# A change to a kernel

A Trainium2 kernel in raw Bass. Each change is traced through the code before it is run; then its result is given, and at the end why.

## The inputs

The reference program's inputs, by name, type and shape:

~~~text
x: float32 [32, 256, 256]
ctx_1024: float32 [32, 256, 256]
itok_Bx1xSx1_0_63: int32 [32, 1, 256, 1]
L0_attn_Wq: float32 [256, 1024]
L0_attn_Wk: float32 [256, 256]
L0_attn_Wv: float32 [256, 256]
L0_attn_Wo: float32 [1024, 256]
L0_xattn_ln_q_w: float32 [256]
L0_xattn_ln_q_b: float32 [256]
L0_xattn_w_q: float32 [256, 256]
L0_xattn_b_q: float32 [256]
L0_xattn_ln_k_w: float32 [256]
L0_xattn_ln_k_b: float32 [256]
L0_xattn_w_k: float32 [256, 256]
L0_xattn_b_k: float32 [256]
L0_xattn_ln_v_w: float32 [256]
L0_xattn_ln_v_b: float32 [256]
L0_xattn_w_v: float32 [256, 256]
L0_xattn_b_v: float32 [256]
L0_xattn_ln_o_w: float32 [256]
L0_xattn_ln_o_b: float32 [256]
L0_xattn_w_o: float32 [256, 256]
L0_xattn_b_o: float32 [256]
L0_ffn_w_gate: float32 [1024, 256]
L0_ffn_w_up: float32 [1024, 256]
L0_ffn_w_down: float32 [256, 1024]
~~~

## The kernel

This version passes the check below. Parts that the changes do not touch are left out, as marked.

~~~python
from contextlib import ExitStack
import numpy as np
import concourse.bass as bass
from concourse import mybir
ALU = mybir.AluOpType
ACT = mybir.ActivationFunctionType
F32 = mybir.dt.float32
BF16 = mybir.dt.bfloat16
F32R = mybir.dt.float32r
I32 = mybir.dt.int32
AX_X = mybir.AxisListType.X
P = 128
B, L, D = 32, 256, 256
TT = L // P
KT = D // P
H, KV, HD = 16, 4, 64
PAIRS = H // 2
XH, XD = 16, 16
WIN = 64
XT = 4
INNER = 1024
IC = INNER // P
MAGIC = 12582912.0
BIG = 1.0e30
EPS = 1e-5
SLOTS = 4
FACTOR = (1.0, 2.0 ** -1, 2.0 ** -4, 2.0 ** -5)
HEAD_ORDER = [8 * (j // 4) + j % 4 + 4 * c for j in range(PAIRS) for c in range(2)]
HALVES = [XD * h + d for h in range(XH) for d in (*range(0, XD, 2), *range(1, XD, 2))]
COUNT = dict(
# ... lines 31 to 36 left out
    SX_mm=4, sx_neg=32, px_exp=8, TX_mm=8, pTx_ready=8, OX_mm=2, ox_ready=2, BX_mm=2, sx_recip=2, o_ready=2,
    o_st=2, o_mv=2, o_eps=1, o_rstd=1, NO_mm=1, noT_hi=1, noT_ready=1, PO_mm=1, y2_ready=1,
    f_st=2, f_mv=2, f_eps=1, f_neg=1, f_rstd=1, f_bias=1, x2_ready=1,
    quant_x=4, xs_ready=1, xs_tanh=1, xq_shift=1, xq_ready=1, XQ_mm=1, xqT_ready=1, G_mm=4, tanh_ready=4, gate_ready=4, U_mm=4, h_ready=4,
    quant_h=8, hs_ready=2, hq_shift=2, hq_ready=2, HT_mm=2, hqT_ready=2, D_mm=2, y3_ready=2,
    z_st=2, z_mv=2, z_eps=1, z_neg=1, z_rstd=1, z_bias=1, out_ready=1, w_mean=1,
)
BANKS = dict(K=3, V=3, Q=3, kT=4, qT=4, O=4, W=4, T=2, TX=3, G=5, U=6, NX=7, QX=7, QXT=7, KV=7, KXT=7, OX=7, BX=7,
             NO=7, PO=7, XQ=7, HT=7, D=7)
SCORES = (0, 1)
XSCORES = (5, 6)
LAST_BANKS = {("KV", 0): 0, ("KV", 1): 1, ("KXT",): 0, ("NX",): 4, ("QX",): 2, ("QXT",): 4, ("OX", 0): 2, ("OX", 1): 2, ("BX", 0): 0, ("BX", 1): 1,
              ("NO",): 2, ("PO",): 4, ("HT", 0): 7, ("HT", 1): 4, ("D", 0): 2, ("D", 1): 3}
LAST_BANKS.update({("TX", s, e): 3 + e for s in range(4) for e in range(2)})
LAST_BANKS.update({(kind, n): (5, 6, 0, 1)[2 * (n % 2) + (kind == "U")] for kind in "GU" for n in range(4)})
LAST_XSCORES = (0, 1)
RAW = 8
BODY = {
    "sp": [
        (2, 'load_cell'), (3, 'load_vs'), (2, 'load_ctxT'), (3, 'fill_kx'), (2, 'load_xtok'), (2, 'load_ctx'),
        (0, 'load_xT'), (4, 'store'),
    ],
    "pe": [
        (4, 'HT', 1), (1, 'S', 0), (1, 'qT', 1), (3, 'TX', 3, 0), (4, 'D', 1), (3, 'TX', 3, 1), (2, 'T', 15), (1, 'S', 1),
        (3, 'OX', 1), (1, 'Q', 0, 2), (3, 'BX', 0), (2, 'O', 3), (1, 'T', 0), (3, 'BX', 1), (1, 'Q', 1, 2), (3, 'NO'),
# ... lines 62 to 99 left out
HEAD = {
# ... lines 101 to 226 left out
TAIL = {
# ... lines 228 to 232 left out
    "pe": [
        (28, 'HT', 1), (31, 'S', 0), (31, 'qT', 1), (29, 'TX', 3, 0), (28, 'D', 1), (29, 'TX', 3, 1), (30, 'T', 15),
        (31, 'S', 1), (29, 'OX', 1), (31, 'Q', 0, 2), (29, 'BX', 0), (30, 'O', 3), (31, 'T', 0), (29, 'BX', 1),
        (31, 'Q', 1, 2), (29, 'NO'), (31, 'T', 1), (31, 'S', 2), (29, 'PO'), (30, 'W', 1), (30, 'KV', 0), (31, 'qT', 2),
        (31, 'T', 2), (31, 'V'), (30, 'KV', 1), (31, 'T', 3), (31, 'S', 3), (31, 'O', 0), (29, 'XQ'), (31, 'T', 4),
        (30, 'NX'), (31, 'T', 5), (31, 'S', 4), (29, 'G', 0), (29, 'U', 0), (30, 'QX'), (31, 'qT', 3), (29, 'G', 1),
        (29, 'U', 1), (31, 'T', 6), (30, 'KXT'), (29, 'G', 2), (31, 'T', 7), (31, 'S', 5), (29, 'U', 2), (31, 'O', 1),
        (31, 'T', 8), (29, 'G', 3), (29, 'U', 3), (30, 'QXT'), (31, 'T', 9), (31, 'S', 6), (30, 'SX', 0), (31, 'W', 0),
        (31, 'T', 10), (30, 'TX', 0, 0), (30, 'SX', 1), (30, 'TX', 0, 1), (31, 'T', 11), (31, 'S', 7), (30, 'TX', 1, 0),
        (30, 'SX', 2), (31, 'O', 2), (30, 'TX', 1, 1), (29, 'HT', 0), (30, 'SX', 3), (30, 'OX', 0), (30, 'TX', 2, 0),
        (31, 'T', 12), (29, 'D', 0), (30, 'TX', 2, 1), (29, 'HT', 1), (30, 'TX', 3, 0), (29, 'D', 1), (30, 'TX', 3, 1),
        (30, 'OX', 1), (31, 'KV', 0), (31, 'T', 13), (30, 'BX', 0), (31, 'T', 14), (31, 'KV', 1), (30, 'BX', 1),
        (31, 'T', 15), (30, 'NO'), (31, 'O', 3), (30, 'PO'), (31, 'KXT'), (31, 'W', 1), (31, 'fill', 3, 5), (30, 'XQ'),
        (31, 'NX'), (31, 'fill', 3, 6), (30, 'G', 0), (30, 'U', 0), (31, 'QX'), (30, 'G', 1), (31, 'fill', 3, 12),
        (31, 'QXT'), (30, 'U', 1), (31, 'fill', 3, 3), (31, 'SX', 0), (31, 'fill', 2, 12), (31, 'SX', 1), (31, 'TX', 0, 0),
        (31, 'TX', 0, 1), (30, 'G', 2), (30, 'U', 2), (31, 'SX', 2), (31, 'TX', 1, 0), (31, 'TX', 1, 1), (30, 'G', 3),
        (30, 'U', 3), (31, 'SX', 3), (31, 'OX', 0), (31, 'TX', 2, 0), (31, 'TX', 2, 1), (31, 'fill', 7, 4), (31, 'TX', 3, 0),
        (31, 'TX', 3, 1), (31, 'OX', 1), (30, 'HT', 0), (31, 'BX', 0), (31, 'BX', 1), (31, 'fill', 5, 4), (31, 'NO'),
        (30, 'D', 0), (30, 'HT', 1), (31, 'PO'), (30, 'D', 1), (31, 'fill', 5, 42), (31, 'XQ'), (31, 'fill', 3, 2),
        (31, 'G', 0), (31, 'U', 0), (31, 'G', 1), (31, 'U', 1), (31, 'fill', 3, 8), (31, 'G', 2), (31, 'U', 2),
        (31, 'fill', 3, 8), (31, 'G', 3), (31, 'U', 3), (31, 'fill', 3, 16), (31, 'HT', 0), (31, 'fill', 3, 8), (31, 'D', 0),
        (31, 'fill', 3, 8), (31, 'HT', 1), (31, 'fill', 5, 4), (31, 'D', 1),
    ],
    "dve": [
        (29, 'SX', 3), (30, 'CS'), (28, 'D', 0), (30, 'R', 15), (31, 'kT'), (28, 'HT', 1), (31, 'S', 0), (30, 'mask'),
        (28, 'D', 1), (28, 'ZS'), (31, 'qT', 1), (31, 'R', 0), (31, 'R', 1), (31, 'S', 1), (31, 'R', 2), (29, 'BX', 0),
        (31, 'Q', 0, 2), (29, 'BX', 1), (29, 'OS'), (30, 'O', 3), (29, 'NO'), (31, 'S', 2), (31, 'Q', 1, 2), (29, 'PO'),
        (29, 'FS'), (30, 'W', 1), (31, 'R', 3), (31, 'R', 4), (31, 'R', 5), (30, 'KV', 0), (29, 'QN'), (31, 'qT', 2),
        (29, 'QC'), (30, 'KV', 1), (31, 'S', 3), (31, 'R', 6), (29, 'XQ'), (30, 'YS'), (31, 'O', 0), (30, 'NX'),
        (31, 'R', 7), (31, 'S', 4), (29, 'U', 0), (30, 'QX'), (29, 'U', 1), (31, 'qT', 3), (30, 'KXT'), (31, 'R', 8),
        (31, 'R', 9), (29, 'HS', 0), (29, 'U', 2), (31, 'S', 5), (30, 'QXT'), (29, 'U', 3), (31, 'O', 1), (31, 'S', 6),
        (31, 'R', 10), (31, 'R', 11), (31, 'R', 12), (30, 'SX', 0), (31, 'W', 0), (29, 'HS', 1), (30, 'SX', 1), (31, 'S', 7),
        (29, 'HC', 0), (30, 'SX', 2), (29, 'HT', 0), (29, 'HC', 1), (31, 'R', 13), (31, 'R', 14), (31, 'R', 15),
        (30, 'SX', 3), (31, 'CS'), (29, 'D', 0), (29, 'HT', 1), (29, 'D', 1), (29, 'ZS'), (31, 'mask'), (31, 'O', 2),
        (31, 'KV', 0), (30, 'BX', 0), (30, 'BX', 1), (31, 'KV', 1), (30, 'OS'), (30, 'NO'), (31, 'O', 3), (30, 'PO'),
        (30, 'FS'), (31, 'KXT'), (30, 'QN'), (30, 'QC'), (31, 'W', 1), (31, 'YS'), (30, 'XQ'), (31, 'NX'), (30, 'U', 0),
        (31, 'QX'), (31, 'QXT'), (30, 'U', 1), (31, 'SX', 0), (30, 'HS', 0), (31, 'SX', 1), (31, 'TX', 0, 1), (30, 'U', 2),
        (31, 'SX', 2), (31, 'TX', 1, 1), (30, 'U', 3), (31, 'SX', 3), (31, 'TX', 2, 1), (30, 'HC', 0), (30, 'HS', 1),
        (31, 'TX', 3, 1), (30, 'HT', 0), (31, 'BX', 0), (31, 'BX', 1), (31, 'OS'), (30, 'HC', 1), (31, 'NO'), (30, 'D', 0),
        (30, 'HT', 1), (31, 'PO'), (31, 'FS'), (30, 'D', 1), (30, 'ZS'), (31, 'X2'), (31, 'QN'), (31, 'QC'), (31, 'XQ'),
        (31, 'U', 0), (31, 'U', 1), (31, 'HS', 0), (31, 'U', 2), (31, 'U', 3), (31, 'HC', 0), (31, 'HS', 1), (31, 'HT', 0),
        (31, 'HC', 1), (31, 'D', 0), (31, 'HT', 1), (31, 'D', 1), (31, 'ZS'), (31, 'out'),
    ],
    "act": [
        (29, 'TX', 1, 1), (29, 'SX', 2), (29, 'OX', 0), (29, 'TX', 2, 0), (30, 'T', 13), (31, 'kT'), (29, 'TX', 2, 1),
        (29, 'SX', 3), (29, 'TX', 3, 0), (30, 'T', 14), (31, 'qT', 1), (29, 'TX', 3, 1), (31, 'S', 0), (29, 'OX', 1),
        (30, 'T', 15), (31, 'S', 1), (31, 'Q', 0, 2), (30, 'O', 3), (31, 'T', 0), (28, 'out'), (29, 'NO'), (31, 'Q', 1, 2),
        (31, 'T', 1), (31, 'S', 2), (29, 'X2'), (31, 'qT', 2), (31, 'V'), (31, 'T', 2), (31, 'T', 3), (31, 'S', 3),
        (31, 'O', 0), (31, 'T', 4), (30, 'NX'), (29, 'G', 0), (31, 'T', 5), (31, 'S', 4), (29, 'G', 1), (31, 'qT', 3),
        (31, 'T', 6), (31, 'C'), (29, 'G', 2), (31, 'T', 7), (31, 'O', 1), (31, 'T', 8), (29, 'G', 3), (31, 'S', 5),
        (31, 'T', 9), (31, 'S', 6), (30, 'SX', 0), (30, 'TX', 0, 0), (31, 'T', 10), (30, 'TX', 0, 1), (30, 'SX', 1),
        (31, 'T', 11), (30, 'TX', 1, 0), (31, 'S', 7), (30, 'TX', 1, 1), (30, 'SX', 2), (30, 'OX', 0), (30, 'TX', 2, 0),
        (30, 'SX', 3), (30, 'TX', 2, 1), (30, 'TX', 3, 0), (30, 'TX', 3, 1), (31, 'O', 2), (31, 'T', 12), (30, 'OX', 1),
        (31, 'T', 13), (31, 'T', 14), (31, 'T', 15), (30, 'NO'), (31, 'O', 3), (29, 'out'), (30, 'X2'), (31, 'NX'),
        (30, 'G', 0), (30, 'G', 1), (31, 'SX', 0), (31, 'TX', 0, 0), (31, 'SX', 1), (30, 'G', 2), (31, 'TX', 1, 0),
        (31, 'SX', 2), (30, 'G', 3), (31, 'OX', 0), (31, 'TX', 2, 0), (31, 'SX', 3), (31, 'TX', 3, 0), (31, 'OX', 1),
        (31, 'NO'), (30, 'out'), (31, 'G', 0), (31, 'G', 1), (31, 'G', 2), (31, 'G', 3),
    ],
    "pool": [
        (30, 'R', 11), (30, 'R', 12), (28, 'HS', 1), (30, 'R', 13), (30, 'R', 14), (30, 'C'), (30, 'R', 15), (31, 'R', 0),
        (31, 'R', 1), (31, 'R', 2), (28, 'ZS'), (30, 'CS'), (31, 'Q', 0, 2), (29, 'OS'), (31, 'Q', 1, 2), (29, 'FS'),
        (31, 'R', 3), (31, 'R', 4), (31, 'R', 5), (29, 'QN'), (31, 'R', 6), (30, 'YS'), (30, 'KV', 1), (30, 'X1'),
        (31, 'R', 7), (31, 'R', 8), (31, 'R', 9), (30, 'QX'), (31, 'R', 10), (31, 'R', 11), (31, 'C'), (29, 'HS', 0),
        (29, 'HS', 1), (31, 'R', 12), (31, 'R', 13), (31, 'R', 14), (31, 'R', 15), (31, 'CS'), (29, 'ZS'), (30, 'OS'),
        (31, 'KV', 1), (30, 'FS'), (30, 'QN'), (31, 'YS'), (31, 'X1'), (30, 'HS', 0), (30, 'HS', 1), (31, 'OS'), (31, 'FS'),
        (30, 'ZS'), (31, 'HS', 0), (31, 'ZS'),
    ],
}
P_WIDE, P_BIAS, P_CENTRED, P_CROSSED, PRE_DVE = 4, 14, 38, 43, 56
EMPTIED = {
# ... lines 303 to 322 left out
def home(batch, kind, *args):
    return LAST_BANKS.get((kind, *args), BANKS.get(kind)) if batch == B - 1 else BANKS.get(kind)
def xscores(batch):
    return LAST_XSCORES if batch == B - 1 else XSCORES
def holds(batch, kind, args, bank):
    if kind in ("SX", "S"):
        return bank in (xscores(batch) if kind == "SX" else SCORES)
    return bank == (RAW if kind in ("load_xT", "load_ctxT") else home(batch, kind, *args))
FILL = max(x[0] for steps in BODY.values() for x in steps) + 1
def order(engine):
    return HEAD[engine] + [(it - lag, *step) for it in range(FILL, B) for lag, *step in BODY[engine]] + TAIL[engine]
def freed(sem, bank, steps, n):
    for batch, *step in reversed(steps[:n]):
        if holds(batch, step[0], step[1:], bank) or (step == ["prep", 5] and bank == 7):
            if batch == B - 1 and step[0] == "TX":
                _, s, e = step
                return (sem["pTx_last"], s + 1) if e else (sem["pTx_ready"], batch * COUNT["pTx_ready"] + s + 1)
            name, k = EMPTIED[tuple(step)]
            return sem[name], batch * COUNT[name] + k + 1
    return sem["begun"], 1
def build(nc, a, out):
    with ExitStack() as ctx:
        def sb(name, shape, dt=F32):
            return ctx.enter_context(nc.sbuf_tensor(name, shape, dt))
        sem = {name: ctx.enter_context(nc.semaphore(name)) for name in COUNT}
        sem["pTx_last"] = ctx.enter_context(nc.semaphore("pTx_last"))
        sem["begun"] = ctx.enter_context(nc.semaphore("begun"))
        first_loaded = [ctx.enter_context(nc.semaphore(f"first{i}_loaded")) for i in range(3)]
        tables_loaded = [ctx.enter_context(nc.semaphore(f"{n}_loaded")) for n in ("rope", "alibi")]
        gb_loaded = ctx.enter_context(nc.semaphore("gb_loaded"))
        w_split = ctx.enter_context(nc.semaphore("w_split"))
        w_rounded = ctx.enter_context(nc.semaphore("w_rounded"))
        crossed_rounded = ctx.enter_context(nc.semaphore("crossed_rounded"))
        w_sums = ctx.enter_context(nc.semaphore("w_sums"))
        later_loaded = [ctx.enter_context(nc.semaphore(f"{n}_loaded")) for n in ("crossed", "wo", "ternary")]
        pool_consts = ctx.enter_context(nc.semaphore("pool_consts"))
        pre_dve = ctx.enter_context(nc.semaphore("pre_dve"))
        waits_passed = ctx.enter_context(nc.semaphore("waits_passed"))
        pre_pe = ctx.enter_context(nc.semaphore("pre_pe"))
        wo_split = ctx.enter_context(nc.semaphore("wo_split"))
        kx_cleared = ctx.enter_context(nc.semaphore("kx_cleared"))
        psum = [ctx.enter_context(nc.psum_tensor(f"bank{i}", [P, 512], F32)) for i in range(8)]
        def at(name, batch, k=0):
            count = batch * COUNT[name] + k + 1
            return (sem[name], count) if count > 0 else (sem["begun"], 1)
        def landed(name, batch):
            return at(name, batch, COUNT[name] - 1)
        QKV = (2 * KV + H) * HD
# ... lines 371 to 397 left out
        wk1 = sb("wk1", [P, 3])
# ... lines 399 to 413 left out
        qtok = sb("qtok", [P, TT, 8 * HD])
# ... lines 415 to 434 left out
        qx_tok = sb("qx_tok", [P, TT, D])
        kx_tok = sb("kx_tok", [P, TT, D])
        ctxt = kx_tok
        q_sin = sb("q_sin", [P, TT, D])
# ... lines 439 to 455 left out
        ax = sb("ax", [P, 6, TT])
# ... lines 457 to 504 left out
        POOL_CONSTS = 8
        block = ctx.enter_context(nc.Block())
        @block.sync
        def _(sp):
            def one(ap, b):
                return ap[bass.ds(b, 1)]
            def run(steps):
                for place, (b, *step) in enumerate(steps):
# ... lines 513 to 567 left out
                    elif kind == "store":
                        sp.wait_ge(*at("out_ready", b))
                        sp.dma_start(one(out_dram, b).rearrange("a p t d -> (a p) t d"), (x2_last if b == B - 1 else y3[:])).then_inc(sem["stored"], 16)
            run(order("sp"))
            sp.wait_ge(*landed("stored", B - 1))
        @block.tensor
        def _(pe):
            mm = nc.tensor.matmul
            def transposes(bank, blocks):
                for n, src in enumerate(blocks):
                    last = nc.tensor.transpose(bank[:, n * P:(n + 1) * P], src, ident[:])
                return last
            def transposes16(bank, blocks):
                for n, src in enumerate(blocks):
                    last = nc.tensor.transpose(bank[:].bitcast(BF16)[:, n * P:(n + 1) * P], src, ident16[:])
                return last
            def project(n, t, to, cols):
                parts = ((x_hi, w_hi), (x_lo, w_hi), (x_hi, w_lo))
                for i in range(KT * 3):
                    k, (xs, ws) = i // 3, parts[i % 3]
                    last = mm(to, xs[:, k, t * P:(t + 1) * P], ws[:, k, cols], start=i == 0, stop=i == KT * 3 - 1)
                return last
            def by_token(bank, xs, ws):
                parts = ((xs[0], ws[0]), (xs[1], ws[0]), (xs[0], ws[1]))
                for t in range(TT):
                    for i in range(KT * 3):
                        k, (x, w) = i // 3, parts[i % 3]
                        last = mm(bank[:, t * D:(t + 1) * D], x[:, k, t * P:(t + 1) * P], w[:, k, :], start=i == 0, stop=i == KT * 3 - 1)
                return last
# ... lines 597 to 623 left out
            def run(steps):
                for place, (b, *step) in enumerate(steps):
# ... lines 626 to 723 left out
                    elif kind == "QXT":
                        pe.wait_ge(*at("qx_rot", b))
                        pe.wait_ge(*freed(sem, bank, steps, place))
                        transposes(psum[bank], [qx_tok[:, t, k * P:(k + 1) * P] for k in range(KT) for t in range(TT)])\
# ... lines 728 to 742 left out
                    elif kind == "SX":
# ... lines 744 to 755 left out
                        else:
                            pe.sem_inc(waits_passed, 1)
                            for i in range(2):
                                for r in range(2):
# ... lines 760 to 800 left out
                    elif kind == "XQ":
                        pe.wait_ge(*at("xq_ready", b))
                        pe.wait_ge(*freed(sem, bank, steps, place))
                        transposes16(psum[bank], [xq[:, t, k * P:(k + 1) * P] for k in range(KT) for t in range(TT)])\
# ... lines 805 to 840 left out
        def _(dve):
            v = nc.vector
            def prepare(n):
# ... lines 844 to 858 left out
                elif n == 2:
                    for m in range(2):
                        for t in range(TT):
                            rows = qk_bias[:, m, :].rearrange("p (h d) -> p h d", h=XH)
                            dst = tok_bias[m][:, t, :].rearrange("p (h d) -> p h d", h=XH)
                            sines = sin_bias[m][:, t, :].rearrange("p (h d) -> p h d", h=XH)
                            v.tensor_tensor(dst, rows, ropex[:, m, 0, t:t + 1, :].to_broadcast([P, XH, XD]), ALU.mult).then_inc(pre_dve, 1)
                            for i in range(2):
                                v.tensor_tensor(sines[:, :, i * 8:(i + 1) * 8], rows[:, :, (1 - i) * 8:(2 - i) * 8],
                                                ropex[:, m, 1, t:t + 1, i * 8:(i + 1) * 8].to_broadcast([P, XH, 8]), ALU.mult).then_inc(pre_dve, 1)
                elif n == 3:
                    dve.wait_ge(pre_dve, P_BIAS + 12)
# ... lines 871 to 900 left out
            def ternary(m):
                done = P_CROSSED + 4 + 3 * m
                v.tensor_scalar(stage[m], stage[m], wrec[:, m:m + 1], MAGIC, ALU.mult, ALU.add).then_inc(pre_dve, 1)
                dve.wait_ge(pre_dve, done + 1)
                v.tensor_scalar(stage[m], stage[m], MAGIC, 1.0, ALU.subtract, ALU.min).then_inc(pre_dve, 1)
                dve.wait_ge(pre_dve, done + 2)
                v.tensor_scalar((wg16, wu16, wd16)[m][:].rearrange("p k n -> p (k n)"), stage[m], -1.0, None, ALU.max).then_inc(pre_dve, 1)
                dve.wait_ge(pre_dve, done + 3)
            def run(steps):
                for place, (b, *step) in enumerate(steps):
# ... lines 911 to 955 left out
                    elif kind == "S":
                        p, = args
                        dve.wait_ge(*at("S_mm", b, p))
                        dve.sem_inc(waits_passed, 1)
                        for q in range(2):
                            for c in range(2):
# ... lines 962 to 986 left out
                    elif kind == "YS":
# ... lines 988 to 990 left out
                        dve.wait_ge(*at("y_st", b, 1))
                        dve.sem_inc(waits_passed, 1)
                        for t in range(TT):
                            v.bn_aggr(y_mv[:, t, :], y_bn[:, t, :]).then_inc(sem["y_mv"], 1)
                    elif kind == "NX":
                        dve.wait_ge(*at("yT_hi", b))
                        v.tensor_tensor(yT_lo[:], bank[:].rearrange("p (k n) -> p k n", k=KT), yT_hi[:].bitcast(F32), ALU.subtract)\
                            .then_inc(sem["yT_ready"], 1)
                    elif kind == "NO":
                        dve.wait_ge(*at("noT_hi", b))
                        v.tensor_tensor(noT_lo[:], bank[:].rearrange("p (k n) -> p k n", k=KT), noT_hi[:].bitcast(F32), ALU.subtract)\
                            .then_inc(sem["noT_ready"], 1)
                    elif kind == "QX":
                        dve.wait_ge(*at("o_st", b - 1, 1))
                        dve.wait_ge(*at("xq_ready", b - 1))
                        dve.wait_ge(*at("y_rstd", b))
                        dve.wait_ge(*at("QX_mm", b))
                        for t in range(TT):
                            heads = bank[:, t * D:(t + 1) * D].rearrange("p (h n) -> p h n", h=XH)
                            sines = q_sin[:, t, :].rearrange("p (h n) -> p h n", h=XH)
                            scale = y_rstd[:, TT + t:TT + t + 1]
                            v.scalar_tensor_tensor(out=qx_tok[:, t, :].rearrange("p (h n) -> p h n", h=XH), in0=heads, scalar=scale,
                                                   in1=ropex[:, 1, 0, t:t + 1, :].to_broadcast([P, XH, XD]), op0=ALU.mult, op1=ALU.mult)
                            for i in range(2):
                                ins = v.scalar_tensor_tensor(
                                    out=sines[:, :, i * 8:(i + 1) * 8], in0=heads[:, :, (1 - i) * 8:(2 - i) * 8], scalar=scale,
                                    in1=ropex[:, 1, 1, t:t + 1, i * 8:(i + 1) * 8].to_broadcast([P, XH, 8]), op0=ALU.mult, op1=ALU.mult)
                        ins.then_inc(sem["qx_prod"], 1)
                        if b == B - 1:
                            dve.wait_ge(*at("qx_prod", b))
                            v.tensor_tensor(qx_tok[:], qx_tok[:], q_sin[:], ALU.add).then_inc(sem["qx_rot"], 1)
                    elif kind == "QXT":
                        dve.wait_ge(*at("QXT_mm", b))
                        v.tensor_tensor(qx[:], bank[:].rearrange("p (k n) -> p k n", k=KT), turned_bias[:, 1, :, :], ALU.add)\
                            .then_inc(sem["qxT_ready"], 1)
                    elif kind == "CS":
                        dve.wait_ge(*landed("ctx_loaded", b))
                        for t in range(TT):
                            v.bn_stats(c_bn[:, t, :], ctxt[:, t, :]).then_inc(sem["c_st"], 1)
                        dve.wait_ge(*at("c_st", b, 1))
                        dve.sem_inc(waits_passed, 1)
                        for t in range(TT):
                            v.bn_aggr(c_mv[:, t, :], c_bn[:, t, :]).then_inc(sem["c_mv"], 1)
                    elif kind == "KV":
# ... lines 1035 to 1044 left out
                        for i in range(2):
                            ins = v.scalar_tensor_tensor(
                                out=sines[:, :, i * 8:(i + 1) * 8], in0=heads[:, :, (1 - i) * 8:(2 - i) * 8], scalar=scale,
                                in1=ropex[:, 0, 1, t:t + 1, i * 8:(i + 1) * 8].to_broadcast([P, XH, 8]), op0=ALU.mult, op1=ALU.mult)
                        ins.then_inc(sem["kx_prod"], 1)
                        v.scalar_tensor_tensor(out=vx[:, t, :, 0:XD], in0=bank[:, D:2 * D].rearrange("p (h n) -> p h n", h=XH),
                                               scalar=c_rstd[:, t:t + 1], in1=brow[:, 0, :].rearrange("p (h n) -> p h n", h=XH),
# ... lines 1052 to 1065 left out
                    elif kind == "SX":
# ... lines 1067 to 1069 left out
                        dve.wait_ge(*at("SX_mm", b, s))
                        dve.sem_inc(waits_passed, 1)
                        for r in range(2):
                            for h in range(4):
# ... lines 1074 to 1082 left out
                    elif kind == "X2":
                        dve.wait_ge(*at("f_rstd", b))
                        dve.sem_inc(waits_passed, 1)
                        for t in range(TT):
                            ins = v.tensor_scalar(x2_last[:, t, :], y2[:, t, :], f_mv[:, t, 0:1], f_rstd[:, t:t + 1], ALU.subtract, ALU.mult)
                        ins.then_inc(sem["x2_ready"], 1)
                    elif kind == "out":
                        dve.wait_ge(*at("z_rstd", b))
                        dve.sem_inc(waits_passed, 1)
                        for t in range(TT):
                            ins = v.tensor_scalar(x2_last[:, t, :], x2_last[:, t, :], z_mv[:, t, 0:1], z_rstd[:, t:t + 1], ALU.subtract, ALU.mult)
                        ins.then_inc(sem["out_ready"], 1)
                    elif kind == "BX":
                        q, = args
# ... lines 1097 to 1100 left out
                        v.tensor_tensor(o_tok[:, q, :].rearrange("p (h n) -> p h n", h=XH), heads[:, :, 0:XD],
                                        recx[:, q, :].unsqueeze(2).to_broadcast([P, XH, XD]), ALU.mult).then_inc(sem["o_ready"], 1)
                    elif kind == "OS":
                        dve.wait_ge(*at("o_ready", b, 1))
                        for t in range(TT):
                            v.bn_stats(o_bn[:, t, :], o_tok[:, t, :]).then_inc(sem["o_st"], 1)
                        dve.wait_ge(*at("o_st", b, 1))
                        dve.sem_inc(waits_passed, 1)
                        for t in range(TT):
                            v.bn_aggr(o_mv[:, t, :], o_bn[:, t, :]).then_inc(sem["o_mv"], 1)
                    elif kind == "PO":
# ... lines 1112 to 1114 left out
                        for t in range(TT):
                            ins = v.scalar_tensor_tensor(out=y2[:, t, :], in0=bank[:, t * D:(t + 1) * D], scalar=o_rstd[:, t:t + 1],
                                                         in1=x1[:, t, :], op0=ALU.mult, op1=ALU.add)
                        ins.then_inc(sem["y2_ready"], 1)
                    elif kind == "FS":
                        dve.wait_ge(*at("y2_ready", b))
                        for t in range(TT):
                            v.bn_stats(f_bn[:, t, :], y2[:, t, :]).then_inc(sem["f_st"], 1)
                        dve.wait_ge(*at("f_st", b, 1))
                        dve.sem_inc(waits_passed, 1)
                        for t in range(TT):
                            v.bn_aggr(f_mv[:, t, :], f_bn[:, t, :]).then_inc(sem["f_mv"], 1)
                    elif kind == "QN":
                        dve.wait_ge(*at("x2_ready", b))
                        v.tensor_reduce(amx[:], x2_last if b == B - 1 else x2[:], AX_X, ALU.max, apply_absolute_value=True).then_inc(sem["quant_x"], 1)
                        dve.wait_ge(*at("quant_x", b, 0))
                        for t in range(TT):
                            ins = v.tensor_scalar(ax[:, 0, t:t + 1], amx[:, t:t + 1], EPS, None, ALU.max)
                        ins.then_inc(sem["quant_x"], 1)
                        dve.wait_ge(*at("quant_x", b, 1))
                        v.reciprocal(ax[:, 1, :], ax[:, 0, :]).then_inc(sem["quant_x"], 1)
                        for t in range(TT):
                            ins = v.tensor_scalar(ax[:, 3, t:t + 1], ax[:, 0, t:t + 1], 1.0 / 127.0, None, ALU.mult)
                        ins.then_inc(sem["quant_x"], 1)
                        dve.wait_ge(*at("quant_x", b, 2))
                        for t in range(TT):
                            ins = v.tensor_scalar(ax[:, 2, t:t + 1], ax[:, 1, t:t + 1], 127.0, None, ALU.mult)
                        ins.then_inc(sem["xs_ready"], 1)
                        dve.wait_ge(*at("tanh_ready", b - 1, 3))
                        dve.wait_ge(*at("quant_x", b, 3))
                        for t in range(TT):
                            v.tensor_scalar(ax[:, 5, t:t + 1], ax[:, 3, t:t + 1], ax[:, 3, t:t + 1], wk1[:, 1:2], ALU.mult, ALU.mult)
                        for t in range(TT):
                            ins = v.tensor_scalar(ax[:, 4, t:t + 1], ax[:, 3, t:t + 1], wk1[:, 0:1], None, ALU.mult)
                        ins.then_inc(sem["xs_tanh"], 1)
                        if b == B - 1:
                            dve.wait_ge(*at("xs_ready", b))
                            dve.sem_inc(waits_passed, 1)
                            for t in range(TT):
                                ins = v.tensor_scalar(xshift[:, t, :], x2_last[:, t, :], ax[:, 2, t:t + 1], MAGIC, ALU.mult, ALU.add)
                            ins.then_inc(sem["xq_shift"], 1)
                    elif kind == "QC":
                        dve.wait_ge(*at("xq_shift", b))
                        dve.wait_ge(*at("XQ_mm", b - 1))
                        v.tensor_scalar(xq[:], xshift[:], MAGIC, 127.0, ALU.subtract, ALU.min).then_inc(sem["xq_ready"], 1)
                    elif kind == "XQ":
                        dve.wait_ge(*at("XQ_mm", b))
                        v.tensor_scalar(xqT[:], bank[:].bitcast(BF16)[:, 0:KT * L].rearrange("p (k n) -> p k n", k=KT),
                                        -128.0, None, ALU.max).then_inc(sem["xqT_ready"], 1)
                    elif kind == "U":
                        n, = args
                        t, c = n // 2, n % 2
                        part = hh[:, t, c * 512:(c + 1) * 512]
                        dve.wait_ge(*at("tanh_ready", b, n))
                        v.scalar_tensor_tensor(out=part, in0=part, scalar=1.0, in1=psum[home(b, "G", n)][:], op0=ALU.add, op1=ALU.mult)\
# ... lines 1170 to 1173 left out
                    elif kind == "HS":
# ... lines 1175 to 1177 left out
                        dve.wait_ge(*at("quant_h", b, 4 * t))
                        v.tensor_scalar(hs[:, 1, t:t + 1], hs[:, 0, t:t + 1], ax[:, 5, t:t + 1], EPS, ALU.mult, ALU.max).then_inc(sem["quant_h"], 1)
                        dve.wait_ge(*at("quant_h", b, 4 * t + 1))
                        v.reciprocal(hs[:, 2, t:t + 1], hs[:, 1, t:t + 1]).then_inc(sem["quant_h"], 1)
                        v.tensor_scalar(hs[:, 4, t:t + 1], hs[:, 1, t:t + 1], 1.0 / 127.0, wk1[:, 2:3], ALU.mult, ALU.mult).then_inc(sem["quant_h"], 1)
                        dve.wait_ge(*at("quant_h", b, 4 * t + 2))
                        v.tensor_scalar(hs[:, 3, t:t + 1], hs[:, 2, t:t + 1], 127.0, ax[:, 5, t:t + 1], ALU.mult, ALU.mult).then_inc(sem["hs_ready"], 1)
                        if b == B - 1 and t == 1:
                            dve.wait_ge(*at("hs_ready", b, t))
                            v.tensor_scalar(hh[:, t, :], hh[:, t, :], hs[:, 3, t:t + 1], MAGIC, ALU.mult, ALU.add).then_inc(sem["hq_shift"], 1)
                    elif kind == "HC":
                        t, = args
                        dve.wait_ge(*at("hq_shift", b, t))
                        dve.wait_ge(*at("HT_mm", b, t - 1))
                        v.tensor_scalar(hq[:], hh[:, t, :], MAGIC, 127.0, ALU.subtract, ALU.min).then_inc(sem["hq_ready"], 1)
                    elif kind == "HT":
                        t, = args
# ... lines 1195 to 1203 left out
                    elif kind == "ZS":
                        dve.wait_ge(*at("y3_ready", b, 1))
                        for t in range(TT):
                            v.bn_stats(z_bn[:, t, :], (x2_last if b == B - 1 else y3)[:, t, :]).then_inc(sem["z_st"], 1)
                        dve.wait_ge(*at("z_st", b, 1))
                        dve.sem_inc(waits_passed, 1)
                        for t in range(TT):
                            v.bn_aggr(z_mv[:, t, :], z_bn[:, t, :]).then_inc(sem["z_mv"], 1)
# ... lines 1212 to 1214 left out
        def _(act):
            def run(steps):
                for place, (b, *step) in enumerate(steps):
# ... lines 1218 to 1255 left out
                    elif kind == "X2":
                        act.wait_ge(*landed("stored", b - 1))
                        act.wait_ge(*at("f_bias", b))
                        for t in range(TT):
                            ins = nc.scalar.activation(x2[:, t, :], y2[:, t, :], ACT.Identity, bias=f_bias[:, t:t + 1], scale=f_rstd[:, t:t + 1])
                        ins.then_inc(sem["x2_ready"], 1)
                    elif kind == "out":
                        act.wait_ge(*at("z_bias", b))
                        for t in range(TT):
                            ins = nc.scalar.activation(y3[:, t, :], y3[:, t, :], ACT.Identity, bias=z_bias[:, t:t + 1], scale=z_rstd[:, t:t + 1])
                        ins.then_inc(sem["out_ready"], 1)
                    elif kind == "Q":
                        t, c = args
                        n = 2 * c + t - 1
                        act.wait_ge(*at("proj_mm", b, n))
                        nc.scalar.copy(qtok[:, t, :], bank[:]).then_inc(sem["q_raw"], 1)
                    elif kind == "V":
                        act.wait_ge(*at("O_mm", b - 1, 3))
# ... lines 1274 to 1309 left out
                    elif kind == "SX":
                        s, = args
                        for i in range(8):
# ... lines 1313 to 1315 left out
                            if i % 4 == 3:
                                ins.then_inc(sem["px_exp"], 1)
                    elif kind == "TX":
                        s, e = args
# ... lines 1320 to 1335 left out
                            .then_inc(sem["tanh_ready"], 1)
# ... lines 1337 to 1340 left out
        def _(pool):
            g = nc.gpsimd
            def run(steps):
                for place, (b, *step) in enumerate(steps):
# ... lines 1345 to 1364 left out
                    elif kind == "Q":
# ... lines 1366 to 1371 left out
                        pool.wait_ge(*at("rot_prod", b, n + 1))
                        g.tensor_tensor(qtok[:, t, :], qtok[:, t, :], by_sin[:], ALU.add).then_inc(sem["rot_sum"], 1)
                    elif kind == "R":
                        n, = args
# ... lines 1376 to 1379 left out
                    elif kind == "YS":
                        pool.wait_ge(*at("y_mv", b, 1))
                        pool.sem_inc(waits_passed, 1)
                        g.tensor_scalar(y_var[:, 0:TT], y_mv[:, :, 1], EPS, None, ALU.add).then_inc(sem["y_eps"], 1)
                        g.tensor_scalar(y_var[:, TT:2 * TT], y_mv[:, :, 1], 1.0 + EPS, EPS * EPS, ALU.mult, ALU.add).then_inc(sem["y_eps"], 1)
# ... lines 1385 to 1387 left out
                    elif kind == "X1":
                        pool.wait_ge(*at("x2_ready", b - 1))
                        pool.wait_ge(*at("y_rstd", b))
                        pool.sem_inc(waits_passed, 1)
                        for t in range(TT):
                            ins = g.tensor_scalar(x1[:, t, :], y[:, t, :], y_negm[:, t:t + 1], y_rstd[:, t:t + 1], ALU.add, ALU.mult)
                        ins.then_inc(sem["x1_norm"], 1)
                        pool.wait_ge(*at("x1_norm", b))
                        g.tensor_tensor(x1[:], x1[:], brow[:, 1:2, :].to_broadcast([P, TT, D]), ALU.add).then_inc(sem["x1_ready"], 1)
                    elif kind == "QX":
                        pool.wait_ge(*at("qx_prod", b))
                        g.tensor_tensor(qx_tok[:], qx_tok[:], q_sin[:], ALU.add).then_inc(sem["qx_rot"], 1)
                    elif kind == "KV" and args[0] == 1:
                        pool.wait_ge(*at("kx_prod", b, 1))
                        g.tensor_tensor(kx_tok[:], kx_tok[:], k_sin[:], ALU.add).then_inc(sem["kx_rot"], 1)
                    elif kind == "CS":
                        pool.wait_ge(*at("c_mv", b, 1))
                        pool.sem_inc(waits_passed, 1)
                        g.tensor_scalar(c_var[:, 0:TT], c_mv[:, :, 1], EPS, None, ALU.add).then_inc(sem["c_eps"], 1)
                        pool.wait_ge(*at("c_eps", b))
                        g.tensor_tensor(c_rstd[:, 0:TT], c_var[:, 0:TT], minus_half[:, 0:TT], ALU.pow).then_inc(sem["c_rstd"], 1)
                    elif kind == "OS":
                        pool.wait_ge(*at("o_mv", b, 1))
                        pool.sem_inc(waits_passed, 1)
                        g.tensor_scalar(o_var[:, 0:TT], o_mv[:, :, 1], EPS, None, ALU.add).then_inc(sem["o_eps"], 1)
                        pool.wait_ge(*at("o_eps", b))
                        g.tensor_tensor(o_rstd[:, 0:TT], o_var[:, 0:TT], minus_half[:, 0:TT], ALU.pow).then_inc(sem["o_rstd"], 1)
                    elif kind == "FS":
                        pool.wait_ge(*at("f_mv", b, 1))
                        pool.sem_inc(waits_passed, 1)
                        g.tensor_scalar(f_var[:, 0:TT], f_mv[:, :, 1], EPS, None, ALU.add).then_inc(sem["f_eps"], 1)
                        if b < B - 1:
# ... lines 1420 to 1426 left out
                    elif kind == "QN":
                        pool.wait_ge(*at("xq_ready", b - 1))
                        pool.wait_ge(*at("xs_ready", b))
                        pool.sem_inc(waits_passed, 1)
                        for t in range(TT):
                            ins = g.tensor_scalar(xshift[:, t, :], x2[:, t, :], ax[:, 2, t:t + 1], MAGIC, ALU.mult, ALU.add)
                        ins.then_inc(sem["xq_shift"], 1)
                    elif kind == "HS":
                        t, = args
                        pool.wait_ge(*at("hs_ready", b, t))
                        pool.sem_inc(waits_passed, 1)
                        g.tensor_scalar(hh[:, t, :], hh[:, t, :], hs[:, 3, t:t + 1], MAGIC, ALU.mult, ALU.add).then_inc(sem["hq_shift"], 1)
                    elif kind == "ZS":
                        pool.wait_ge(*at("z_mv", b, 1))
                        pool.sem_inc(waits_passed, 1)
                        g.tensor_scalar(z_var[:, 0:TT], z_mv[:, :, 1], EPS, None, ALU.add).then_inc(sem["z_eps"], 1)
                        if b < B - 1:
# ... lines 1444 to 1462 left out
def rope_table(n, dim, first):
    inv = (np.float32(1.0) / np.power(np.float32(10000.0), np.arange(0, dim, 2, dtype=np.float32) / np.float32(dim))).astype(np.float32)
    freqs = (np.arange(first, first + n, dtype=np.float32)[:, None] * inv[None, :]).astype(np.float32)
    emb = np.concatenate([freqs, freqs], axis=-1).astype(np.float64)
    return np.cos(emb), np.sin(emb)
def by_tile(table):
    return table.reshape(TT, P, -1).transpose(1, 0, 2).reshape(P, -1)
def constants():
    f = lambda x: np.ascontiguousarray(x, dtype=np.float32)
    cos, sin = rope_table(L, HD, 0)
# ... lines 1473 to 1484 left out
def kernel(**inputs):
# ... lines 1486 to 1504 left out
    aps = {k: nc.dram_tensor(f"in_{k}", v.shape, mybir.dt.from_np(v.dtype), kind="ExternalInput").ap() for k, v in arrays.items()}
    out = nc.dram_tensor("out_y", (B * L, D), F32, kind="ExternalOutput").ap()
# ... lines 1507 to 1510 left out
~~~

## The check

Each version is built for the chip and then run in the instruction-level simulator with its race detector on. The run must end, and the outputs must be finite and agree with the reference within bounds. A version can fail by a data race, a semaphore race, a deadlock, NaN or inf, wrong values, a read of memory that it has not written, or a refusal by the build. The simulator fills memory that was never written with NaN and refuses most reads of bytes that still belong to an earlier tile. The race detector takes semaphore waits and drains, with what follows from them, as order. Queue order serves between TensorE's matmuls and transposes, except in the row-tile case below; on another engine it does not order a compute instruction's write after an earlier compute instruction's read, whatever the distance. It also counts as data races, when nothing orders them, two engines on one PSUM bank and 32-partition quadrant, reads included; two matmuls from different row tiles of one tiling mode into one bank and quadrant; and two Pool instructions in which different Q7 cores both read or both write the same 16 partitions, the cores being counted from each operand's start partition. A wait on an engine's compute instruction covers its earlier compute instructions. Most reads of SBUF or PSUM bytes last written under another tensor's name are refused, padding included.

## Change 1, to the kernel above

~~~diff
--- before.py
+++ after.py
@@ -46,7 +46,7 @@
 SCORES = (0, 1)
 XSCORES = (5, 6)
 LAST_BANKS = {("KV", 0): 0, ("KV", 1): 1, ("KXT",): 0, ("NX",): 4, ("QX",): 2, ("QXT",): 4, ("OX", 0): 2, ("OX", 1): 2, ("BX", 0): 0, ("BX", 1): 1,
-              ("NO",): 2, ("PO",): 4, ("HT", 0): 7, ("HT", 1): 4, ("D", 0): 2, ("D", 1): 3}
+              ("NO",): 2, ("PO",): 4, ("XQ",): 4, ("HT", 0): 7, ("HT", 1): 4, ("D", 0): 2, ("D", 1): 3}
 LAST_BANKS.update({("TX", s, e): 3 + e for s in range(4) for e in range(2)})
 LAST_BANKS.update({(kind, n): (5, 6, 0, 1)[2 * (n % 2) + (kind == "U")] for kind in "GU" for n in range(4)})
 LAST_XSCORES = (0, 1)
@@ -242,16 +242,17 @@
         (30, 'SX', 2), (31, 'O', 2), (30, 'TX', 1, 1), (29, 'HT', 0), (30, 'SX', 3), (30, 'OX', 0), (30, 'TX', 2, 0),
         (31, 'T', 12), (29, 'D', 0), (30, 'TX', 2, 1), (29, 'HT', 1), (30, 'TX', 3, 0), (29, 'D', 1), (30, 'TX', 3, 1),
         (30, 'OX', 1), (31, 'KV', 0), (31, 'T', 13), (30, 'BX', 0), (31, 'T', 14), (31, 'KV', 1), (30, 'BX', 1),
-        (31, 'T', 15), (30, 'NO'), (31, 'O', 3), (30, 'PO'), (31, 'KXT'), (31, 'W', 1), (31, 'fill', 3, 5), (30, 'XQ'),
-        (31, 'NX'), (31, 'fill', 3, 6), (30, 'G', 0), (30, 'U', 0), (31, 'QX'), (30, 'G', 1), (31, 'fill', 3, 12),
-        (31, 'QXT'), (30, 'U', 1), (31, 'fill', 3, 3), (31, 'SX', 0), (31, 'fill', 2, 12), (31, 'SX', 1), (31, 'TX', 0, 0),
-        (31, 'TX', 0, 1), (30, 'G', 2), (30, 'U', 2), (31, 'SX', 2), (31, 'TX', 1, 0), (31, 'TX', 1, 1), (30, 'G', 3),
-        (30, 'U', 3), (31, 'SX', 3), (31, 'OX', 0), (31, 'TX', 2, 0), (31, 'TX', 2, 1), (31, 'fill', 7, 4), (31, 'TX', 3, 0),
-        (31, 'TX', 3, 1), (31, 'OX', 1), (30, 'HT', 0), (31, 'BX', 0), (31, 'BX', 1), (31, 'fill', 5, 4), (31, 'NO'),
-        (30, 'D', 0), (30, 'HT', 1), (31, 'PO'), (30, 'D', 1), (31, 'fill', 5, 42), (31, 'XQ'), (31, 'fill', 3, 2),
-        (31, 'G', 0), (31, 'U', 0), (31, 'G', 1), (31, 'U', 1), (31, 'fill', 3, 8), (31, 'G', 2), (31, 'U', 2),
-        (31, 'fill', 3, 8), (31, 'G', 3), (31, 'U', 3), (31, 'fill', 3, 16), (31, 'HT', 0), (31, 'fill', 3, 8), (31, 'D', 0),
-        (31, 'fill', 3, 8), (31, 'HT', 1), (31, 'fill', 5, 4), (31, 'D', 1),
+        (31, 'T', 15), (30, 'NO'), (31, 'O', 3), (30, 'PO'), (31, 'KXT'), (31, 'W', 1), (31, 'fill', 3, 3), (31, 'NX'),
+        (31, 'fill', 3, 10), (31, 'QX'), (31, 'fill', 3, 14), (30, 'XQ'), (31, 'QXT'), (30, 'G', 0), (30, 'U', 0),
+        (31, 'SX', 0), (30, 'G', 1), (30, 'U', 1), (31, 'fill', 2, 6), (31, 'SX', 1), (31, 'TX', 0, 0), (31, 'TX', 0, 1),
+        (30, 'G', 2), (30, 'U', 2), (31, 'SX', 2), (31, 'TX', 1, 0), (31, 'TX', 1, 1), (30, 'G', 3), (30, 'U', 3),
+        (31, 'fill', 7, 4), (31, 'SX', 3), (31, 'OX', 0), (31, 'TX', 2, 0), (31, 'TX', 2, 1), (31, 'fill', 7, 8),
+        (31, 'TX', 3, 0), (31, 'TX', 3, 1), (31, 'fill', 7, 8), (31, 'OX', 1), (30, 'HT', 0), (31, 'BX', 0), (31, 'BX', 1),
+        (31, 'fill', 5, 8), (31, 'NO'), (30, 'D', 0), (31, 'PO'), (30, 'HT', 1), (31, 'fill', 5, 36), (30, 'D', 1),
+        (31, 'fill', 5, 12), (31, 'XQ'), (31, 'fill', 3, 2), (31, 'G', 0), (31, 'U', 0), (31, 'G', 1), (31, 'U', 1),
+        (31, 'fill', 3, 8), (31, 'G', 2), (31, 'U', 2), (31, 'fill', 3, 8), (31, 'G', 3), (31, 'U', 3), (31, 'fill', 3, 16),
+        (31, 'HT', 0), (31, 'fill', 3, 12), (31, 'D', 0), (31, 'fill', 3, 6), (31, 'HT', 1), (31, 'fill', 5, 4),
+        (31, 'D', 1),
     ],
     "dve": [
         (29, 'SX', 3), (30, 'CS'), (28, 'D', 0), (30, 'R', 15), (31, 'kT'), (28, 'HT', 1), (31, 'S', 0), (30, 'mask'),
@@ -265,11 +266,11 @@
         (29, 'HC', 0), (30, 'SX', 2), (29, 'HT', 0), (29, 'HC', 1), (31, 'R', 13), (31, 'R', 14), (31, 'R', 15),
         (30, 'SX', 3), (31, 'CS'), (29, 'D', 0), (29, 'HT', 1), (29, 'D', 1), (29, 'ZS'), (31, 'mask'), (31, 'O', 2),
         (31, 'KV', 0), (30, 'BX', 0), (30, 'BX', 1), (31, 'KV', 1), (30, 'OS'), (30, 'NO'), (31, 'O', 3), (30, 'PO'),
-        (30, 'FS'), (31, 'KXT'), (30, 'QN'), (30, 'QC'), (31, 'W', 1), (31, 'YS'), (30, 'XQ'), (31, 'NX'), (30, 'U', 0),
-        (31, 'QX'), (31, 'QXT'), (30, 'U', 1), (31, 'SX', 0), (30, 'HS', 0), (31, 'SX', 1), (31, 'TX', 0, 1), (30, 'U', 2),
-        (31, 'SX', 2), (31, 'TX', 1, 1), (30, 'U', 3), (31, 'SX', 3), (31, 'TX', 2, 1), (30, 'HC', 0), (30, 'HS', 1),
-        (31, 'TX', 3, 1), (30, 'HT', 0), (31, 'BX', 0), (31, 'BX', 1), (31, 'OS'), (30, 'HC', 1), (31, 'NO'), (30, 'D', 0),
-        (30, 'HT', 1), (31, 'PO'), (31, 'FS'), (30, 'D', 1), (30, 'ZS'), (31, 'X2'), (31, 'QN'), (31, 'QC'), (31, 'XQ'),
+        (30, 'FS'), (31, 'KXT'), (31, 'W', 1), (31, 'YS'), (31, 'NX'), (30, 'QN'), (31, 'QX'), (30, 'QC'), (30, 'XQ'),
+        (31, 'QXT'), (30, 'U', 0), (31, 'SX', 0), (30, 'U', 1), (30, 'HS', 0), (31, 'SX', 1), (31, 'TX', 0, 1), (30, 'U', 2),
+        (31, 'SX', 2), (31, 'TX', 1, 1), (30, 'U', 3), (31, 'SX', 3), (31, 'TX', 2, 1), (30, 'HC', 0), (31, 'TX', 3, 1),
+        (30, 'HS', 1), (30, 'HT', 0), (31, 'BX', 0), (31, 'BX', 1), (31, 'OS'), (31, 'NO'), (30, 'HC', 1), (30, 'D', 0),
+        (31, 'PO'), (31, 'FS'), (30, 'HT', 1), (31, 'X2'), (31, 'QN'), (31, 'QC'), (31, 'XQ'), (30, 'D', 1), (30, 'ZS'),
         (31, 'U', 0), (31, 'U', 1), (31, 'HS', 0), (31, 'U', 2), (31, 'U', 3), (31, 'HC', 0), (31, 'HS', 1), (31, 'HT', 0),
         (31, 'HC', 1), (31, 'D', 0), (31, 'HT', 1), (31, 'D', 1), (31, 'ZS'), (31, 'out'),
     ],
@@ -284,9 +285,9 @@
         (31, 'T', 11), (30, 'TX', 1, 0), (31, 'S', 7), (30, 'TX', 1, 1), (30, 'SX', 2), (30, 'OX', 0), (30, 'TX', 2, 0),
         (30, 'SX', 3), (30, 'TX', 2, 1), (30, 'TX', 3, 0), (30, 'TX', 3, 1), (31, 'O', 2), (31, 'T', 12), (30, 'OX', 1),
         (31, 'T', 13), (31, 'T', 14), (31, 'T', 15), (30, 'NO'), (31, 'O', 3), (29, 'out'), (30, 'X2'), (31, 'NX'),
-        (30, 'G', 0), (30, 'G', 1), (31, 'SX', 0), (31, 'TX', 0, 0), (31, 'SX', 1), (30, 'G', 2), (31, 'TX', 1, 0),
+        (30, 'G', 0), (31, 'SX', 0), (31, 'TX', 0, 0), (30, 'G', 1), (31, 'SX', 1), (30, 'G', 2), (31, 'TX', 1, 0),
         (31, 'SX', 2), (30, 'G', 3), (31, 'OX', 0), (31, 'TX', 2, 0), (31, 'SX', 3), (31, 'TX', 3, 0), (31, 'OX', 1),
-        (31, 'NO'), (30, 'out'), (31, 'G', 0), (31, 'G', 1), (31, 'G', 2), (31, 'G', 3),
+        (31, 'NO'), (31, 'G', 0), (30, 'out'), (31, 'G', 1), (31, 'G', 2), (31, 'G', 3),
     ],
     "pool": [
         (30, 'R', 11), (30, 'R', 12), (28, 'HS', 1), (30, 'R', 13), (30, 'R', 14), (30, 'C'), (30, 'R', 15), (31, 'R', 0),
@@ -1002,12 +1003,14 @@
                             .then_inc(sem["noT_ready"], 1)
                     elif kind == "QX":
                         dve.wait_ge(*at("o_st", b - 1, 1))
-                        dve.wait_ge(*at("xq_ready", b - 1))
+                        sin = qtok[:, :, 0:D] if b == B - 1 else q_sin[:]
+                        if b < B - 1:
+                            dve.wait_ge(*at("xq_ready", b - 1))
                         dve.wait_ge(*at("y_rstd", b))
                         dve.wait_ge(*at("QX_mm", b))
                         for t in range(TT):
                             heads = bank[:, t * D:(t + 1) * D].rearrange("p (h n) -> p h n", h=XH)
-                            sines = q_sin[:, t, :].rearrange("p (h n) -> p h n", h=XH)
+                            sines = sin[:, t, :].rearrange("p (h n) -> p h n", h=XH)
                             scale = y_rstd[:, TT + t:TT + t + 1]
                             v.scalar_tensor_tensor(out=qx_tok[:, t, :].rearrange("p (h n) -> p h n", h=XH), in0=heads, scalar=scale,
                                                    in1=ropex[:, 1, 0, t:t + 1, :].to_broadcast([P, XH, XD]), op0=ALU.mult, op1=ALU.mult)
@@ -1018,7 +1021,7 @@
                         ins.then_inc(sem["qx_prod"], 1)
                         if b == B - 1:
                             dve.wait_ge(*at("qx_prod", b))
-                            v.tensor_tensor(qx_tok[:], qx_tok[:], q_sin[:], ALU.add).then_inc(sem["qx_rot"], 1)
+                            v.tensor_tensor(qx_tok[:], qx_tok[:], sin, ALU.add).then_inc(sem["qx_rot"], 1)
                     elif kind == "QXT":
                         dve.wait_ge(*at("QXT_mm", b))
                         v.tensor_tensor(qx[:], bank[:].rearrange("p (k n) -> p k n", k=KT), turned_bias[:, 1, :, :], ALU.add)\
@@ -1140,19 +1143,19 @@
                         for t in range(TT):
                             ins = v.tensor_scalar(ax[:, 2, t:t + 1], ax[:, 1, t:t + 1], 127.0, None, ALU.mult)
                         ins.then_inc(sem["xs_ready"], 1)
-                        dve.wait_ge(*at("tanh_ready", b - 1, 3))
-                        dve.wait_ge(*at("quant_x", b, 3))
-                        for t in range(TT):
-                            v.tensor_scalar(ax[:, 5, t:t + 1], ax[:, 3, t:t + 1], ax[:, 3, t:t + 1], wk1[:, 1:2], ALU.mult, ALU.mult)
-                        for t in range(TT):
-                            ins = v.tensor_scalar(ax[:, 4, t:t + 1], ax[:, 3, t:t + 1], wk1[:, 0:1], None, ALU.mult)
-                        ins.then_inc(sem["xs_tanh"], 1)
                         if b == B - 1:
                             dve.wait_ge(*at("xs_ready", b))
                             dve.sem_inc(waits_passed, 1)
                             for t in range(TT):
                                 ins = v.tensor_scalar(xshift[:, t, :], x2_last[:, t, :], ax[:, 2, t:t + 1], MAGIC, ALU.mult, ALU.add)
                             ins.then_inc(sem["xq_shift"], 1)
+                        dve.wait_ge(*at("tanh_ready", b - 1, 3))
+                        dve.wait_ge(*at("quant_x", b, 3))
+                        for t in range(TT):
+                            v.tensor_scalar(ax[:, 5, t:t + 1], ax[:, 3, t:t + 1], ax[:, 3, t:t + 1], wk1[:, 1:2], ALU.mult, ALU.mult)
+                        for t in range(TT):
+                            ins = v.tensor_scalar(ax[:, 4, t:t + 1], ax[:, 3, t:t + 1], wk1[:, 0:1], None, ALU.mult)
+                        ins.then_inc(sem["xs_tanh"], 1)
                     elif kind == "QC":
                         dve.wait_ge(*at("xq_shift", b))
                         dve.wait_ge(*at("XQ_mm", b - 1))
~~~

### Trace

1. The hunks in order.
   - `LAST_BANKS` gains `("XQ",): 4`, so the last batch's XQ moves from PSUM bank 7 to bank 4.
   - TAIL "pe": XQ(30) moves behind NX(31) and QX(31), G/U(30) move among SX(31), PO(31) goes ahead of HT 1(30), and fill banks and counts change.
   - TAIL "dve": QN, QC and XQ(30) move behind W 1, YS and NX(31), with QX(31) between QN and QC. D 1 and ZS(30) move behind XQ(31).
   - TAIL "act": SX 0 and TX 0 0(31) go ahead of G 1(30), and G 0(31) ahead of out(30).
   - DVE QX: for b=31 the sine product goes to `qtok[:, :, 0:D]`, and the `xq_ready` wait is skipped.
   - DVE QN: the last batch's `xshift` write goes ahead of the `tanh_ready` wait and of the `ax` rows 5 and 4.

2. Bank 4 for XQ(31). `freed` walks back from (31,'XQ'). D 1(30) and HT 1(30) sit in bank 7, so the nearest bank 4 holder is PO(31). Its value is read by the DVE instruction that increments `y2_ready`. EMPTIED is left out, but it already has a key for ('PO',), because XQ follows PO in bank 7 in the body. DVE takes `bank` by the same home. The next bank 4 user is HT 1(31), which finds XQ and its release. HT 0(31) in bank 7 now finds D 1(30) directly. The bank handoffs hold.

3. Fills. Their body is left out; the first argument is read here as a bank, and no release names a fill.
   - Bank 3, counts 3, 10 and 14: the last readers were TX(30), already needed by OX(30), and V and Q(31), long before.
   - Bank 2, count 6: QX(31) was read by DVE before `qx_rot`, which PE QXT awaited.
   - Bank 7, counts 4, 8 and 8: XQ(30) was drained before G 0(30) could use `xqT`, and HT 0(30) comes after the fills.
   - Bank 5, count 8: is G 3(30) still being read? PE HT 0(30) waits for `hq_ready` from DVE HC 0, which stands behind U 3 in DVE order, and U 3 waited for ACT's `tanh_ready`. Both reads are covered.
   - Bank 5, counts 36 and 12: nothing new uses the bank until G 0(31).

4. Deadlock around QN(30). DVE runs YS, NX, QN(30), QX(31), QC(30), XQ(30), QXT(31). Pool runs FS(30), QN(30), YS(31). Does QX, needing `y_rstd`(31), wait on something behind itself? Pool YS follows Pool QN(30), which needs `xs_ready`(30) from DVE QN(30), one step ahead of QX. DVE NX needs only `yT_hi` from ACT NX, which follows ACT X2(30); X2 takes `f_bias` from Pool FS(30), ahead of Pool QN. PE XQ(30) waits for `xq_ready` from QC, which needs Pool's `xq_shift`. PE QXT then waits for `qx_rot`, issued earlier on DVE. No circle.

5. The interleaved middle. PE: G 0, U 0, SX 0, G 1, U 1, SX 1, TX 0 0, TX 0 1, G 2. ACT: G 0, SX 0, TX 0 0, G 1, SX 1, G 2, TX 1 0. DVE: U 0, SX 0, U 1, HS 0, SX 1, TX 0 1, U 2.
   - PE G 1 needs bank 5 back from U 0, whose tanh is ACT's G 0.
   - DVE U 1 needs ACT G 1, behind ACT TX 0 0, which needs PE TX 0 0. That stands behind PE SX 1, which needs DVE SX 0 (ahead of U 1), and itself needs the exponentials of SX 0 (ACT, already past). Part of the SX wait is left out.
   - PE G 2 needs U 1; nothing ahead of it needs DVE past U 1.
   - Trip 3: U 3 needs ACT G 3, behind SX 2. SX 2 needs DVE SX 2, ahead of U 3. PE SX 3 follows G 3 and U 3, and DVE SX 3 follows U 3. It advances.

6. The end. PE: HT 0(30), BX, NO, D 0, PO, HT 1, D 1, XQ(31). DVE: HT 0, BX, OS, NO, HC 1, D 0, PO, FS, HT 1, X2, QN, QC, XQ(31), D 1, ZS. PE HT 1 reuses bank 7 after D 0, and D 0 precedes PO on both queues. DVE HC 1 needs `HT_mm`(30,0) and Pool HS 1, both earlier. DVE X2(31) needs Pool FS(31), which precedes Pool ZS(30). DVE XQ(31) needs PE XQ behind PE D 1, which needs only DVE HT 1. ACT G 0(31) needs nothing from out(30), and DVE ZS(30) comes before U 0(31). All released.

7. Data under the late D 1(30) and ZS(30). X2(31) writes `x2_last`, and ZS(30) reads `y3`. The last batch uses `x2_last` instead of `x2` and `y3`; its definition is left out. HS(31), which rewrites `hs`, still follows ZS(30), which waited for `y3_ready`(30,1).

8. `qtok` as sine scratch. Its shape is [128, 2, 512], so `0:256` gives [128, 2, 256], which matches `qx_tok` for the add; both SBUF inputs start at partition 0. Its writers are ACT Q and Pool Q, and its last PE reader is qT 3(31). Does something order DVE's overwrite after that transpose? PE issues qT 3 well ahead of QX(31), DVE waits `QX_mm`(31), and a wait covers that engine's earlier instructions. The Trainium skill page on the tensor engine also says matmuls complete in program order. The `qx_prod` wait precedes the add, as the Trainium skill's vector page requires for a same-engine read after write.

9. The removed `xq_ready`(30) wait. QC(30) now stands behind QX(31), so keeping it would block DVE for ever; skipping it is necessary. What did it guard? `xshift` is defined in left-out lines. The wait fits `xshift` occupying `q_sin`, which the last batch's QX no longer writes. If it occupied `qx_tok` instead, QX(31) would spoil batch 30's shifts; the printed lines do not show that. The `o_st` wait for the other buffer is retained.

10. QN reorder. For b=31 `xshift` is written after `xs_ready`. The earlier reader, QC(30), is behind the `XQ_mm`(30) wait in DVE XQ(30). `ax` rows 5 and 4 keep their `tanh_ready`(30,3) and `quant_x` waits. For b<31 the sequence is unchanged. HS(30) reads of row 5 are covered through `hs_ready`, Pool and HC 1.

11. Weighing. No printed line gives a fault. The residual risks are the hidden aliases of `xshift`, `x2_last` and `qtok`, and the hidden fill body. The riskiest new access is DVE's write into `qtok`, closed by `dve.wait_ge(*at("QX_mm", b))`. The forecast is a pass.

Verdict before the run: it passes the check (chance of passing: 83 in 100).

### Result

The version passed the check.

## Why change 1 passed

A near version deadlocked:

~~~text
DeadlockException: Deadlock detected!
simulate(): machine quiescent with 25 timeline(s) still parked — deadlock:
  core 0 I-1035: parked on SemWait { wait: SyncWait { sync_type: semaphore, id: 217, ant_name: Some("out_ready"), wait_mode: sem_ge_imm, wait_value: Some(31), wait_reg: None }, receive_overhead_ns: 0 }
  core 0 I-22676: parked on SemWait { wait: SyncWait { sync_type: semaphore, id: 210, ant_name: Some("y3_ready"), wait_mode: sem_ge_imm, wait_value: Some(62), wait_reg: None }, receive_overhead_ns: 29 }
[cut]
~~~

From that version to this one:

~~~diff
--- before.py
+++ after.py
@@ -47,5 +47,5 @@
 XSCORES = (5, 6)
 LAST_BANKS = {("KV", 0): 0, ("KV", 1): 1, ("KXT",): 0, ("NX",): 4, ("QX",): 2, ("QXT",): 4, ("OX", 0): 2, ("OX", 1): 2, ("BX", 0): 0, ("BX", 1): 1,
-              ("NO",): 2, ("PO",): 4, ("HT", 0): 7, ("HT", 1): 4, ("D", 0): 2, ("D", 1): 3}
+              ("NO",): 2, ("PO",): 4, ("XQ",): 4, ("HT", 0): 7, ("HT", 1): 4, ("D", 0): 2, ("D", 1): 3}
 LAST_BANKS.update({("TX", s, e): 3 + e for s in range(4) for e in range(2)})
 LAST_BANKS.update({(kind, n): (5, 6, 0, 1)[2 * (n % 2) + (kind == "U")] for kind in "GU" for n in range(4)})
~~~

The riskiest place is PE XQ(31) now that DVE `(30, 'D', 1)` stands behind `(31, 'XQ')`. The line that keeps it right is `("XQ",): 4`.

In the near version, `home(31, "XQ")` falls through to `BANKS`, bank 7. On PE, the nearest earlier bank 7 holder before XQ(31) is D 1(30). `freed` therefore asks for `y3_ready` at 30*2+1+1 = 62, the value in the message. DVE D 1(30) makes that increment, but DVE is held one step earlier: `dve.wait_ge(*at("XQ_mm", b))` in XQ(31) needs the very PE transpose that is waiting. I-22676 is likely that PE wait. I-1035 asks for `out_ready` 31, which is 30+0+1, the store of batch 30; it is a consequence, because out(30) comes after ZS(30), which needs D 1.

With bank 4, `freed` walks past HT 1(30) and D 1(30), both in bank 7, to PO(31). Its release is likely `y2_ready` 32 (`EMPTIED` is left out), which DVE PO gives before XQ(31). Bank 7 is asked for again only by HT 0(31); by then DVE has passed D 1(30).

The rule comes from the code, `freed` and queue order; the message supplies the values.

On a chip. No chip run of this version is shown, and a pass in the simulator leaves that open.

The trace in hindsight. Steps 2 and 6 together carry the deciding point: PO(31) is the holder released, and DVE XQ(31) precedes D 1(30). They never say that bank 7 would close a cycle, and step 11 names `qtok` as the riskiest access instead.

Step 2 is false in "because XQ follows PO in bank 7 in the body": in the printed TAIL rows PO(29) is followed in bank 7 by KV 0(30), and XQ(29) comes after KV 1(30).

Step 10 is false in "QC(30), is behind the `XQ_mm`(30) wait": DVE runs QC(30) ahead of XQ(30), which holds that wait.

Steps 3, 5, 7, 8 and 9 rest partly on left-out lines: fill, the SX waits, `x2_last`, the `qT` reader, `xshift`. The pass settles those doubts for this checker.

To carry over. When a step is moved ahead of another batch's evacuation on the consuming engine, recompute which earlier holder of its PSUM bank `freed` finds, and check that this holder's release is issued before the consumer's wait on the new step.
